# A change to a kernel

A Trainium2 kernel in raw Bass. Each change is traced through the code before it is run; then its result is given, and at the end why.

## The inputs

The reference program's inputs, by name, type and shape:

~~~text
x: float32 [16, 224, 512]
ctx_768: float32 [16, 750, 384]
L0_xattn_Wq: float32 [512, 512]
L0_xattn_bq: float32 [512]
L0_xattn_Wk: float32 [512, 384]
L0_xattn_bk: float32 [512]
L0_xattn_Wv: float32 [512, 384]
L0_xattn_bv: float32 [512]
L0_xattn_Wo: float32 [512, 512]
L0_xattn_bo: float32 [512]
L0_ffn_w1: float32 [8, 512, 256]
L0_ffn_b1: float32 [8, 256]
L0_ffn_w2: float32 [8, 256, 512]
L0_ffn_b2: float32 [8, 512]
L0_ffn_centroids: float32 [8, 512]
L0_ffn_w_route: float32 [8, 512]
~~~

## The kernel

This version passes the check below. Parts that the changes do not touch are left out, as marked.

~~~python
from contextlib import ExitStack
import concourse.bass as bass
from concourse import mybir
F32 = mybir.dt.float32
F32R = mybir.dt.float32r
ALU = mybir.AluOpType
ACT = mybir.ActivationFunctionType
AX = mybir.AxisListType
P = 128
B, NQ, D = 16, 224, 512
NKV, C = 750, 384
H, HD = 16, 32
SCALE = 1.0 / float(HD) ** 0.5
EPS = 1e-5
DC, CC = D // P, C // P
QT, QP = 2, NQ // 2
# ... lines 17 to 21 left out
KHALF = ((0, 376), (376, 374))
# ... lines 23 to 26 left out
RSQRT_STEPS = 12
SCRATCH = {}
def rsqrt(dve, done, before, src, eps, guard, v, y, tmp, first=0, last=RSQRT_STEPS):
    steps = [lambda: dve.tensor_scalar(v, src, eps, None, guard),
             lambda: dve.tensor_scalar(y.bitcast(I32), v.bitcast(I32), 1, None, ALU.logical_shift_right),
             lambda: dve.tensor_scalar(y.bitcast(I32), y.bitcast(I32), -1.0, RSQRT_SEED, ALU.mult, ALU.add)]
    for _ in range(3):
        steps += [lambda: dve.tensor_tensor(out=tmp, in0=y, in1=y, op=ALU.mult),
                  lambda: dve.scalar_tensor_tensor(out=tmp, in0=tmp, scalar=-0.5, in1=v, op0=ALU.mult, op1=ALU.mult),
                  lambda: dve.scalar_tensor_tensor(out=y, in0=tmp, scalar=1.5, in1=y, op0=ALU.add, op1=ALU.mult)]
    assert len(steps) == RSQRT_STEPS
    for n in range(first, last):
        if n:
            dve.wait_ge(done, before + n)
        steps[n]().then_inc(done, 1)
    if last == RSQRT_STEPS:
        dve.wait_ge(done, before + last)
# ... lines 44 to 46 left out
        eng.wait_ge(semaphore, n)
GROUPS = B * NG
SB, MB = 2, 3
# ... lines 50 to 56 stand in the diff
NORM_EPS2 = 1e-24
FT = E * DE // P
TB = 512
NB = B * NQ // TB
TILES = (2 * B * NQ + E * (P - 1)) // P
LC = TILES + 1
DUMP = B * NQ
W_PIECES = 2 * E
ACT_EARLY = E + 3
XG, YO = 6, 4
# ... lines 67 to 69 left out
WIDE = D + 4
# ... lines 71 to 95 left out
def expert_phase(nc, x1_d, w1, b1, w2, b2, centroids, w_route, ident_d, gates_dram, out):
    x, ctxT, wqT, bq, wkT, bk, wvT, bv, woT, bo, ident, x1 = SCRATCH["attention"]
    with ExitStack() as es:
        start = -(-nc.sbuf_base // 32) * 32
        es.enter_context(nc.sbuf_tensor("arena", [P, (nc.sbuf_top - start) // 4 - 8], F32))
        def region(at):
            here = [at]
            def take(name, shape, dt=F32):
                offset, size = here[0], 2 if dt == F16 else 4
                for n in shape[1:]:
                    size *= n
                here[0] += -(-size // 32) * 32
                return nc.alloc_sbuf_tensor_at(name, shape, dt, offset=offset)
            return take, here
        def sem(name):
            return es.enter_context(nc.semaphore(name))
        rows = nc.dram_tensor("rows_d", (2 * DUMP + YO, WIDE), F32, kind="Internal").ap()
        sb, here = region(start)
# ... lines 114 to 134 left out
        oT_h, oT_l = sb("oT_h", [P, OS, NQ], F32R), sb("oT_l", [P, OS, NQ], F32R)
        zone_y = here[0]
        bo_s = sb("bo_s", [P, D])
        x_res = sb("x_res", [P, QT, D])
        y_T = sb("y_T", [P, DC, NQ])
        o_s = sb("o_s", [P, NQ])
        rw = sb("rw", [P, DC, 2 * E])
        mneg = sb("mneg", [XU, P], F32R)
        here[0] = zone_end = max(here[0], zone_c + 4 * E * D + 2 * (2 * TT * P + TT * LC))
        bq_s, bk_s, bv_s = sb("bq_s", [P, NG]), sb("bk_s", [P, NG]), sb("bv_s", [P, NG])
        id_s = sb("id_s", [P, P])
        lgs = sb("lgs", [P, TT, E])
        ones, own, mx = sb("ones", [P, HD]), sb("own", [P, GH]), sb("mx", [P, XU])
        stats, mv = sb("stats", [P, QT, 6]), sb("mv", [P, QT, 2])
        ve, rstd, rtmp = sb("ve", [P, QT]), sb("rstd", [P, QT]), sb("rtmp", [P, QT])
# ... lines 150 to 155 stand in the diff
        in_a, end_a = region(start)
        w1_h, w1_l = in_a("w1_h", [P, E, DC, DE], F32R), in_a("w1_l", [P, E, DC, DE], F32R)
        b1_hl, ones_r = in_a("b1_hl", [P, E, DE], F32R), in_a("ones_r", [P, P], F32R)
# ... lines 159 to 161 left out
        assert end_a[0] <= last_at
        table_t, table_x = in_a("table_t", [P, LC], I32), in_a("table_x", [P, LC], I32)
        which, which_i = in_a("which", [1, LC]), in_a("which_i", [1, LC], I32)
        count, tiles_f = in_a("count", [P, E], I32), in_a("tiles_f", [P, E])
        ends, bases = in_a("ends", [P, E]), in_a("bases", [P, E])
        need = in_a("need", [1, YO, LC], I32)
        low, high = in_a("low", [P, 2, TT], F16), in_a("high", [P, 2, TT], F16)
        above = in_a("above", [P, LC])
        empty, slot_f, later = in_a("empty", [P, LC]), in_a("slot_f", [P, LC]), in_a("later", [P, LC])
        assert end_a[0] <= zone_b
# ... lines 172 to 178 stand in the diff
        b1_th, b1_tl = in_q("b1_th", [2 * E, P], F32R), in_q("b1_tl", [2 * E, P], F32R)
# ... lines 180 to 188 stand in the diff
        totals_at = end_t[0]
        run, prod, slot = in_t("run", [P, E, 2 * TT]), in_t("prod", [P, E, 2 * TT]), in_t("slot", [P, E, 2 * TT])
        after_totals = end_t[0]
        spot, spot_i, low_i = in_t("spot", [P, 2, TT]), in_t("spot_i", [P, 2, TT], I32), in_t("low_i", [P, 2, TT], I32)
        row16, tile16 = in_t("row16", [P, P, CHUNK], F16), in_t("tile16", [P, LC, TT], F16)
        hot_tok1 = in_t("hot_tok1", [P, LC, TT], F16)
        assert end_t[0] <= zone_c
# ... lines 196 to 204 stand in the diff
        xTs = in_c("xTs", [P, 2, 2, DC, P], F32R)
        y_out = in_c("y_out", [P, YO, D])
        assert end_c[0] <= zone_end
        in_h, end_h = region(xTs_at)
        hot_row, hot_tok0 = in_h("hot_row", [P, 2 * CHUNKS, P, CHUNK], F16), in_h("hot_tok0", [P, LC, TT], F16)
        hot_tok = (hot_tok0, hot_tok1)
        assert end_h[0] <= zone_end
        S = es.enter_context(nc.psum_tensor("S", [P, SB, 512], F32))
        X = es.enter_context(nc.psum_tensor("X", [P, 2, 512], F32))
        O = es.enter_context(nc.psum_tensor("O", [P, 512], F32))
# ... lines 215 to 224 left out
        r_in, cent_ss, newton_c, cent_done = sem("r_in"), sem("cent_ss"), sem("newton_c"), sem("cent_done")
        y_stat, y_var, newton2, yn_done = sem("y_stat"), sem("y_var"), sem("newton2"), sem("yn_done")
        lg_copied = sem("lg_copied")
# ... lines 228 to 245 left out
        gate_out, need_done, safe = sem("gate_out"), sem("need_done"), sem("safe")
        ew_in = [sem(f"ew_in{n}") for n in range(W_PIECES)]
        ew_hi, ew_lo = sem("ew_hi"), sem("ew_lo")
        route, gap_exp = sem("route"), sem("gap_exp")
        place, sums_full = sem("place"), sem("sums_full")
        col_done, row_done, hot_used = sem("col_done"), sem("row_done"), sem("hot_used")
        table_step, table_done, which_done = sem("table_step"), sem("table_done"), sem("which_done")
        g_in = [sem(f"g_in{n}") for n in range(XG)]
# ... lines 254 to 257 left out
        added = [sem(f"added{n}") for n in range(YO)]
# ... lines 259 to 265 left out
        rc = y_T[:].rearrange("p c n -> p (c n)")[0:2 * E, 0:D]
# ... lines 267 to 273 left out
        def bank_of(kind, n):
            return M[:, UNITS[kind, n][0], :]
        def wait_full(eng, kind, n):
            bank, count = UNITS[kind, n]
            eng.wait_ge(misc_full[bank], count + 1)
        def wait_free(eng, kind, n):
            bank, count = UNITS[kind, n]
            eng.wait_ge(misc_free[bank], count + 1)
        def freed(kind, n):
            return misc_free[UNITS[kind, n][0]]
        def residual_of(b):
            return x_ln if b == B - 1 else x_res
# ... lines 286 to 292 stand in the diff
            return pe.matmul(out, lhs[1], rhs[0], start=False, stop=last)
        gates_of = rows[0:2 * DUMP, D:WIDE].rearrange("(t p i) d -> i p t d", p=QP, i=2)
        pieces = [(w1[e].rearrange("(c p) n -> p c n", p=P), w1_h[:, e], w1_l[:, e]) for e in range(E)]
        pieces += [(w2[e].rearrange("(c p) n -> p c n", p=P), w2_h[:, e], w2_l[:, e]) for e in range(E)]
        XT, HP, Y = S, X, M[:, 0:2, :]
        def ht(i):
            return M[:, 2, :] if i % 2 else O
        with nc.Block() as block:
            @block.sync
            def _(sp):
                def load_w(n, dst, src):
                    sp.dma_start(dst.rearrange("p (c n) -> p c n", n=D),
# ... lines 305 to 313 left out
                def load_res(b):
# ... lines 315 to 321 left out
                    sp.dma_start(x_res[0:QP, :, :], xv[b]).then_inc(res_in, 16)
                def store_x1(b):
                    for qt in range(QT):
                        wait_free(sp, f"O{qt}", b)
                    sp.dma_start(x1v[b], residual_of(b)[0:QP, :, :]).then_inc(x1_out, 16)
                def store_xn(b):
                    sp.wait_ge(yn_done, QT * (b + 1))
                    for i in range(2):
                        sp.dma_start(xnv[b, i], x_res[0:QP, :, :]).then_inc(xn_out, 16)
# ... lines 331 to 404 left out
                wait_full(sp, "O1", B - 1)
# ... lines 406 to 410 left out
                sp.wait_ge(need_done, 1)
# ... lines 412 to 417 left out
                for n in range(YO):
                    sp.wait_ge(added[n], 16 * (len(range(n, TILES, YO)) + 1))
            @block.gpsimd
            def _(pool):
                def ctx_lo_part(b, c):
# ... lines 423 to 425 left out
                    pool.tensor_tensor(out=ctx_l[:, c, :], in0=ctx_r[:, c, :], in1=ctx_h[:, c, :],
                                       op=ALU.subtract).then_inc(ctx_lo, 1)
                def add_step(g, i):
# ... lines 429 to 434 left out
                    if i == 0:
                        if g >= 2:
                            wait_full(pool, "den", g - 2)
                        pool.tensor_tensor(out=total, in0=tiles[0], in1=tiles[1], op=ALU.add).then_inc(sum_step, 1)
                    else:
                        pool.wait_ge(sum_step, 5 * g + i)
                        pool.tensor_tensor(out=total, in0=total, in1=tiles[half], op=ALU.add).then_inc(sum_step, 1)
# ... lines 442 to 445 left out
                def add_bo(b):
# ... lines 447 to 452 left out
                    for qt in range(QT):
                        x = residual_of(b)[0:QP, qt, :]
                        pool.tensor_tensor(out=x, in0=x, in1=bo_s[0:QP, :], op=ALU.add).then_inc(bo_added, 1)
                def ln_rsqrt(b):
# ... lines 457 to 459 left out
                    pool.wait_ge(ln_var, QT * (b + 1))
                    if b:
                        pool.wait_ge(xn_done, QT * b)
                    pool.tensor_scalar(ve[0:QP, :], mv[0:QP, :, 1], EPS, None, ALU.add).then_inc(newton, 1)
# ... lines 464 to 471 left out
                    pool.tensor_scalar(rtmp[0:QP, :], rtmp[0:QP, :], -0.5, 1.5, ALU.mult, ALU.add).then_inc(newton, 1)
# ... lines 473 to 476 left out
                def y_rsqrt(b):
# ... lines 478 to 480 left out
                    v, y, tmp, off = ve2[0:QP, :], rstd2[0:QP, :], rtmp2[0:QP, :], shift2[0:QP, :]
# ... lines 482 to 498 left out
                    sq, ln = square[0:QP, :], length[0:QP, :]
# ... lines 500 to 535 left out
                def after(g):
# ... lines 537 to 557 left out
                    pool.tensor_tensor(out=token16[:, :], in0=token[:, :], in1=upper_half[:, :], op=ALU.add).then_inc(made, 1)
                def first(g, b):
# ... lines 560 to 590 left out
                def gather(i):
                    if i >= XG:
                        pool.wait_ge(t_full, i - XG + 1)
                        pool.wait_ge(y_done, i - XG + 1)
                    pool.indirect_dma_start(out=xg[:, i % XG, :], out_offset=None, in_=rows,
                                            in_offset=bass.IndirectOffsetOnAxis(ap=table_x[:, i:i + 1], axis=0)
                                            ).then_inc(g_in[i % XG], 16)
                def add_rows(i):
# ... lines 599 to 601 left out
                    pool.indirect_dma_start(out=out[:, :],
                                            out_offset=bass.IndirectOffsetOnAxis(ap=table_t[:, i:i + 1], axis=0),
                                            in_=y_out[:, i % YO, :], in_offset=None, bounds_check=DUMP - 1,
                                            oob_is_err=False, compute_op=ALU.add).then_inc(added[i % YO], 16)
# ... lines 606 to 621 left out
            def _(act):
                def w_split(dst, raw, scale, n):
                    act.wait_ge(w_in[n], 16)
                    act.activation(dst[:, :, :], raw.rearrange("p (c n) -> p c n", n=D), ACT.Copy,
                                   scale=scale).then_inc(w_hi, 1)
                def ctx_hi_part(b, c):
# ... lines 628 to 631 left out
                    act.activation(ctx_h[:, c, :], ctx_r[:, c, :], ACT.Copy).then_inc(ctx_hi, 1)
# ... lines 633 to 636 left out
                def ln_apply(b):
                    if b >= B:
                        return
                    act.wait_ge(newton, LN_STEPS * (b + 1))
                    for qt in range(QT):
                        act.activation(x_ln[0:QP, qt, :], x_ln[0:QP, qt, :], ACT.Identity, bias=shift[0:QP, qt:qt + 1],
                                       scale=rstd[0:QP, qt:qt + 1]).then_inc(xn_done, 1)
                def xT_part(b, i):
# ... lines 645 to 649 left out
                    act.activation(xT_h[:, 2 * i:2 * i + 2, :],
                                   bank_of(f"xT{i}", b)[:, 0:2 * NQ].rearrange("p (c n) -> p c n", c=2),
                                   ACT.Copy).then_inc(xT_hi, 1)
# ... lines 653 to 661 left out
                def q_apart(g):
# ... lines 663 to 667 left out
                    for j in range(GH):
                        act.activation(q_own[:, g % 2, j, :], qh_s[:, g % 2, :], ACT.Copy,
                                       scale=own[:, j:j + 1]).then_inc(own_done, 1)
                def k_hi(g, i):
                    if g >= GROUPS:
                        return
                    off, w = KHALF[i]
# ... lines 675 to 680 left out
                def v_out(b, kt):
# ... lines 682 to 690 left out
                    act.activation(v23[0:KP, b % 2, kt, :], bank[0:KP, 2 * P:4 * P],
                                   ACT.Copy).then_inc(freed(f"V{kt}", b), 1)
                def max_out(g):
# ... lines 694 to 698 left out
                    act.activation(mneg[:, :], bank_of("mT", g)[0:XU, 0:P], ACT.Copy, scale=-1.0).then_inc(freed("mT", g), 1)
# ... lines 700 to 710 left out
                def o_copy(g):
# ... lines 712 to 716 left out
                    act.activation(o_s[:, :], O[:, 0:NQ], ACT.Copy).then_inc(ocopy_done, 1)
                def o_hi(g):
# ... lines 719 to 721 left out
                    if g >= OS:
                        wait_full(act, "O1", (g - OS) // NG)
                    act.activation(oT_h[:, g % OS, :], o_s[:, :], ACT.Identity,
                                   bias=bv_s[:, g % NG:g % NG + 1]).then_inc(oh_done, 1)
                def y_apply(b):
                    if not 0 <= b < B:
                        return
                    act.wait_ge(newton2, shifted(b))
                    if b < B - 1:
                        act.wait_ge(x1_out, 16 * (b + 1))
# ... lines 732 to 740 stand in the diff
                    if b and i == 0:
                        wait_full(act, "lg1", b - 1)
                    wait_full(act, f"yT{i}", b)
                    act.activation(y_T[:, 2 * i:2 * i + 2, :],
                                   bank_of(f"yT{i}", b)[:, 0:2 * NQ].rearrange("p (c n) -> p c n", c=2),
                                   ACT.Copy).then_inc(freed(f"yT{i}", b), 1)
# ... lines 747 to 752 left out
                act.activation(squares, rc[0:E, :], ACT.Square, accum_out=css[:, :]).then_inc(cent_ss, 1)
                ln_apply(0)
                w_split(wq_h, raw_q, SCALE, 1)
                xT_part(0, 0)
# ... lines 757 to 762 stand in the diff
                act.wait_ge(consts, 4)
                def w_part(n):
                    src, hi, lo = pieces[n]
                    act.wait_ge(ew_in[n], 16)
                    act.activation(hi, lo.bitcast(F32), ACT.Copy).then_inc(ew_hi, 1)
                def after(g):
                    if g == GROUPS - 1:
# ... lines 770 to 782 stand in the diff
                            w_part(n)
                def first(g, b):
# ... lines 785 to 790 stand in the diff
                    exps(g, 2)
                    k_hi(g + 2, 1)
                    exps(g, 3)
# ... lines 794 to 851 left out
                def fourth(g, b):
# ... lines 853 to 863 left out
                    exps(g, 4)
                    exps(g, 5)
# ... lines 866 to 874 stand in the diff
                    exps(g, 11)
                    max_out(g + 1)
                for g in range(-2, GROUPS + LAST):
                    (first, second, third, fourth)[g % NG](g, g // NG)
# ... lines 879 to 881 left out
                def x_high(i):
# ... lines 883 to 885 left out
                    act.activation(xTs[:, 0, i % 2, :, :], XT[:, i % 2, :].rearrange("p (c n) -> p c n", n=P),
                                   ACT.Copy).then_inc(xh_done, 1)
# ... lines 888 to 892 left out
                def h_high(i):
# ... lines 894 to 896 left out
                    act.activation(hTs[:, 0, i % 2, :, :], ht(i)[:, 0:DE].rearrange("p (c n) -> p c n", n=P),
                                   ACT.Copy).then_inc(hh_done, 1)
                def y_scale(i):
                    act.wait_ge(y_read, i + 1)
                    act.wait_ge(added[i % YO], 16 * (i // YO + 1))
                    act.wait_ge(g_in[i % XG], 16 * (i // XG + 1))
                    act.activation(y_out[:, i % YO, :], y_raw[:, i % 2, :], ACT.Identity,
                                   scale=xg[:, i % XG, D:D + 1]).then_inc(y_done, 1)
# ... lines 905 to 917 left out
            def _(dve):
                def w_rest(dst, hi, raw, scale, n):
                    dve.wait_ge(w_hi, n + 1)
                    dve.scalar_tensor_tensor(out=dst[:, :, :], in0=raw.rearrange("p (c n) -> p c n", n=D),
                                             scalar=scale, in1=hi[:, :, :], op0=ALU.mult,
                                             op1=ALU.subtract).then_inc(w_lo, 1)
                def ln_stats(b):
# ... lines 925 to 927 left out
                    if b:
                        dve.wait_ge(newton, LN_STEPS * b)
                    for qt in range(QT):
                        dve.bn_stats(stats[0:QP, qt, :], x_ln[0:QP, qt, :]).then_inc(ln_stat, 1)
                    dve.wait_ge(ln_stat, QT * (b + 1))
# ... lines 933 to 935 left out
                def xT_rest(b, i):
# ... lines 937 to 939 left out
                    dve.tensor_tensor(out=xT_l[:, 2 * i:2 * i + 2, :],
                                      in0=bank_of(f"xT{i}", b)[:, 0:2 * NQ].rearrange("p (c n) -> p c n", c=2),
                                      in1=xT_h[:, 2 * i:2 * i + 2, :], op=ALU.subtract).then_inc(freed(f"xT{i}", b), 1)
                def q_lo(g):
# ... lines 944 to 946 left out
                    dve.scalar_tensor_tensor(out=ql_s[:, g % 2, :], in0=bank_of("Q", g)[:, 0:NQ],
                                             scalar=bq_s[:, g % NG:g % NG + 1], in1=qh_s[:, g % 2, :], op0=ALU.add,
                                             op1=ALU.subtract).then_inc(freed("Q", g), 1)
                def k_lo(g, i):
                    if g >= GROUPS:
                        return
                    off, w = KHALF[i]
                    dve.wait_ge(kh_done, 2 * g + i + 1)
                    dve.scalar_tensor_tensor(out=kl_s[:, g % 2, off:off + w], in0=bank_of(f"K{i}", g)[:, 0:w],
                                             scalar=bk_s[:, g % NG:g % NG + 1], in1=kh_s[:, g % 2, off:off + w],
                                             op0=ALU.add, op1=ALU.subtract).then_inc(freed(f"K{i}", g), 1)
                def maximum(g, u):
# ... lines 959 to 963 left out
                    dve.tensor_reduce(mx[:, u:u + 1], X[:, :, 0:HALF[0][1]], AX.XY, ALU.max).then_inc(max_done, 1)
                def invert(g):
# ... lines 966 to 969 left out
                    dve.reciprocal(den, den).then_inc(inverted, 1)
                def normalise(g):
# ... lines 972 to 975 left out
                    dve.tensor_tensor(out=o_s[:, :], in0=o_s[:, :], in1=bank_of("den", g)[:, 0:NQ],
                                      op=ALU.mult).then_inc(freed("den", g), 1)
                def o_lo(g):
# ... lines 979 to 981 left out
                    dve.scalar_tensor_tensor(out=oT_l[:, g % OS, :], in0=o_s[:, :], scalar=bv_s[:, g % NG:g % NG + 1],
                                             in1=oT_h[:, g % OS, :], op0=ALU.add, op1=ALU.subtract).then_inc(ol_done, 1)
                def residual(b, qt):
                    if not 0 <= b < B:
                        return
                    wait_full(dve, f"O{qt}", b)
                    dve.wait_ge(bo_added, QT * b + qt + 1)
                    x = residual_of(b)[0:QP, qt, :]
# ... lines 990 to 1027 stand in the diff
                    both = bank_of(f"lg{qt}", b)[0:QP, 0:2 * E]
                    kept = lgs[0:QP, QT * b + qt, :]
                    dve.tensor_copy(kept, both[:, E:2 * E]).then_inc(lg_copied, 1)
                    dve.wait_ge(lg_copied, QT * b + qt + 1)
                    dve.scalar_tensor_tensor(out=kept, in0=both[:, 0:E], scalar=length[0:QP, qt:qt + 1], in1=kept,
                                             op0=ALU.mult, op1=ALU.add).then_inc(freed(f"lg{qt}", b), 1)
# ... lines 1034 to 1037 left out
                dve.wait_ge(c_in, 16 * C_LOADS)
                dve.tensor_scalar(bq_s[:, :], bq_s[:, :], SCALE, None, ALU.mult).then_inc(consts, 1)
                dve.tensor_reduce(own[:, :], id_s[:, :].rearrange("p (d j) -> p j d", j=GH), AX.X, ALU.add).then_inc(consts, 1)
# ... lines 1041 to 1046 stand in the diff
                w_rest(wv_l, wv_h, raw_v, 1.0, 2)
                w_rest(wo_l, wo_h, raw_o, 1.0, 3)
                def w_part(n):
                    src, hi, lo = pieces[n]
                    dve.wait_ge(ew_hi, n + 1)
# ... lines 1052 to 1069 stand in the diff
                    maximum(g + 1, 1)
                    maximum(g + 1, 2)
                    k_lo(g + 2, 0)
# ... lines 1073 to 1082 left out
                def second(g, b):
# ... lines 1084 to 1092 left out
                    invert(g - 1)
                    normalise(g - 1)
                    maximum(g + 1, 4)
# ... lines 1096 to 1101 stand in the diff
                    maximum(g + 1, 0)
                    q_lo(g + 2)
                    maximum(g + 1, 1)
# ... lines 1105 to 1135 left out
                lg, cd, ranks = lgs[0:QP, :, :], cand[0:QP, :, :], first_of[0:QP, :, :]
# ... lines 1137 to 1141 left out
                wait_free(dve, "lg1", B - 1)
                dve.tensor_reduce(m1, lg, AX.X, ALU.max).then_inc(route, 1)
                dve.wait_ge(route, 1)
                dve.tensor_tensor(out=cd, in0=lg, in1=over_e(m1), op=ALU.is_equal).then_inc(route, 1)
# ... lines 1146 to 1148 left out
                dve.tensor_reduce(bs, cd, AX.X, ALU.max).then_inc(route, 1)
# ... lines 1150 to 1152 left out
                dve.scalar_tensor_tensor(out=lg, in0=p1.bitcast(F32), scalar=MASKED, in1=lg, op0=ALU.mult,
                                         op1=ALU.add).then_inc(route, 1)
                dve.wait_ge(route, 6)
                dve.tensor_reduce(m2, lg, AX.X, ALU.max).then_inc(route, 1)
                dve.wait_ge(route, 7)
                dve.tensor_tensor(out=gp, in0=m2, in1=m1, op=ALU.subtract).then_inc(route, 1)
                dve.tensor_tensor(out=cd, in0=lg, in1=over_e(m2), op=ALU.is_equal).then_inc(route, 1)
# ... lines 1160 to 1162 left out
                dve.tensor_reduce(bs, cd, AX.X, ALU.max).then_inc(route, 1)
# ... lines 1164 to 1168 left out
                dve.tensor_scalar(g1, gp, 1.0, None, ALU.add).then_inc(route, 1)
                dve.wait_ge(route, 13)
                dve.reciprocal(g1, g1).then_inc(route, 1)
# ... lines 1172 to 1181 left out
                dve.tensor_tensor_scan(runs.rearrange("p e k -> p (e k)"), going[0:QP].rearrange("p e k -> p (e k)"), sums,
                                       0.0, ALU.mult, ALU.add).then_inc(place, 1)
                dve.wait_ge(place, 1)
                dve.tensor_scalar(count[0:QP], runs[:, :, 2 * TT - 1], float(P - 1), None, ALU.add).then_inc(place, 1)
                dve.wait_ge(place, 2)
                dve.tensor_scalar(count[0:QP], count[0:QP], 7, None, ALU.logical_shift_right).then_inc(place, 1)
                dve.wait_ge(place, 3)
                dve.tensor_copy(tiles_f[0:QP], count[0:QP]).then_inc(place, 1)
                dve.wait_ge(place, 4)
                dve.tensor_tensor_scan(ends_q, going[0:QP, 0:E, 1], tiles_f[0:QP], 0.0, ALU.mult, ALU.add).then_inc(place, 1)
                dve.wait_ge(place, 5)
                dve.tensor_tensor(out=bases_q, in0=ends_q, in1=tiles_f[0:QP], op=ALU.subtract).then_inc(place, 1)
                dve.wait_ge(place, 6)
                dve.scalar_tensor_tensor(out=prods, in0=bases_q.unsqueeze(2).broadcast_to([QP, E, 2 * TT]),
                                         scalar=float(P), in1=runs, op0=ALU.mult, op1=ALU.add).then_inc(place, 1)
                dve.wait_ge(place, 7)
                dve.tensor_tensor(out=slots, in0=prods, in1=behinds, op=ALU.subtract).then_inc(place, 1)
# ... lines 1199 to 1202 left out
                dve.tensor_reduce(spot[0:QP].rearrange("p i t -> p (i t)"), by_k(slots), AX.X, ALU.add).then_inc(place, 1)
# ... lines 1204 to 1208 left out
                dve.tensor_scalar(spot_i[0:QP], spot_i[0:QP], 7, None, ALU.logical_shift_right).then_inc(place, 1)
# ... lines 1210 to 1213 left out
                def find_columns(i):
                    if i:
                        dve.wait_ge(col_done, 2 * i)
                    dve.tensor_tensor(out=hot_eq[0:QP], in0=tile16[0:QP],
                                      in1=high[0:QP, i, :].unsqueeze(1).broadcast_to([QP, LC, TT]),
                                      op=ALU.is_equal).then_inc(col_done, 1)
                    dve.wait_ge(col_done, 2 * i + 1)
                    dve.tensor_tensor(out=hot_tok[i][0:QP], in0=hot_eq[0:QP],
                                      in1=token16[0:QP, :].unsqueeze(1).broadcast_to([QP, LC, TT]),
                                      op=ALU.mult).then_inc(col_done, 1)
                def find_rows(i, c):
                    tt, n = slice(CHUNK * c, CHUNK * (c + 1)), CHUNKS * i + c
                    dve.tensor_tensor(out=hot_row[0:QP, n], in0=row16[0:QP],
                                      in1=low[0:QP, i, tt].unsqueeze(1).broadcast_to([QP, P, CHUNK]),
                                      op=ALU.is_equal).then_inc(row_done, 1)
                dve.wait_ge(made, 12)
                dve.wait_ge(xn_out, 32 * B)
                for i in range(2):
                    find_columns(i)
                    for c in range(CHUNKS):
                        find_rows(i, c)
                dve.tensor_tensor(out=past[:, :, :], in0=iota[0:1, 0:LC].unsqueeze(2).broadcast_to([1, LC, E - 1]),
                                  in1=ends[0:1, 0:E - 1].unsqueeze(1).broadcast_to([1, LC, E - 1]),
                                  op=ALU.is_ge).then_inc(place, 1)
                dve.wait_ge(place, 16)
# ... lines 1239 to 1256 stand in the diff
                dve.tensor_scalar(later[:, :], seconds, 0.0, None, ALU.not_equal).then_inc(table_step, 1)
                dve.wait_ge(table_step, 1)
                dve.tensor_tensor(out=slot_f[:, :], in0=seconds, in1=slot_f[:, :], op=ALU.add).then_inc(table_step, 1)
                dve.wait_ge(table_step, 3)
                dve.tensor_scalar(empty[:, :], slot_f[:, :], 0.0, float(DUMP - HALF_TOKENS), ALU.is_equal,
# ... lines 1262 to 1264 left out
                dve.scalar_tensor_tensor(out=slot_f[:, :], in0=slot_f[:, :], scalar=float(HALF_TOKENS), in1=empty[:, :],
                                         op0=ALU.add, op1=ALU.add).then_inc(table_step, 1)
                dve.wait_ge(table_step, 6)
                dve.tensor_tensor(out=slot_f[:, :], in0=slot_f[:, :], in1=above[:, :], op=ALU.subtract).then_inc(table_step, 1)
                dve.wait_ge(table_step, 7)
                dve.tensor_copy(table_t[:, :], slot_f[:, :]).then_inc(table_step, 1)
                dve.scalar_tensor_tensor(out=table_x[:, :], in0=slot_f[:, :], scalar=2.0, in1=later[:, :],
# ... lines 1272 to 1278 stand in the diff
                    dve.tensor_tensor(out=xTs[:, 1, i % 2, :, :], in0=XT[:, i % 2, :].rearrange("p (c n) -> p c n", n=P),
                                      in1=xTs[:, 0, i % 2, :, :], op=ALU.subtract).then_inc(xl_done, 1)
                def h_low(i):
                    dve.wait_ge(hh_done, i + 1)
                    dve.tensor_tensor(out=hTs[:, 1, i % 2, :, :],
                                      in0=ht(i)[:, 0:DE].rearrange("p (c n) -> p c n", n=P),
                                      in1=hTs[:, 0, i % 2, :, :], op=ALU.subtract).then_inc(hl_done, 1)
                def expert_of(i):
                    return dve.value_load(which_i[0:1, i:i + 1], min_val=0, max_val=E - 1)
                def y_bias(i, e):
                    dve.wait_ge(y_full, i + 1)
                    if i >= 2:
                        dve.wait_ge(y_done, i - 1)
                    dve.tensor_tensor(out=y_raw[:, i % 2, :], in0=Y[:, i % 2, :], in1=b2_all[:, e, :],
                                      op=ALU.add).then_inc(y_read, 1)
# ... lines 1294 to 1300 stand in the diff
                    if i + 2 < TILES:
                        x_low(i + 2)
                    y_bias(i, e)
# ... lines 1304 to 1307 left out
            def _(pe):
# ... lines 1309 to 1313 left out
                def transpose_x(b, i):
# ... lines 1315 to 1317 left out
                    pe.wait_ge(xn_done, QT * (b + 1))
                    for c in range(2):
                        for qt in range(QT):
                            o = c * NQ + qt * QP
                            last = pe.transpose(out[:, o:o + QP], x_ln[0:QP, qt, P * (2 * i + c):P * (2 * i + c + 1)],
                                                id_s[0:QP, 0:QP])
                    last.then_inc(full, 1)
                def transpose_y(b, i):
# ... lines 1326 to 1337 stand in the diff
                    if not 0 <= b < B:
                        return
                    out, full = claim(f"lg{qt}", b)
# ... lines 1341 to 1343 left out
                    if qt == 0 and b == 0:
                        wait_free(pe, "rw", 0)
                    for c in range(DC):
                        last = pe.matmul(out[0:QP, 0:2 * E], y_T[:, c, QP * qt:QP * (qt + 1)], rw[:, c, :],
                                         start=c == 0, stop=c == DC - 1)
                    last.then_inc(full, 1)
                def project_k(g, i):
                    if g >= GROUPS:
                        return
                    off, w = KHALF[i]
# ... lines 1354 to 1402 left out
                def transpose_max(g):
# ... lines 1404 to 1407 left out
                    pe.transpose(out[0:XU, 0:P], mx[:, :], id_s[:, :]).then_inc(full, 1)
# ... lines 1409 to 1455 left out
                def project_o(b, qt, part):
                    if not 0 <= b < B:
                        return
                    if part == 0:
                        claim(f"O{qt}", b)
# ... lines 1461 to 1463 left out
                    out, full = M[:, UNITS[f"O{qt}", b][0], :], misc_full[UNITS[f"O{qt}", b][0]]
# ... lines 1465 to 1470 left out
                        last.then_inc(full, 1)
                pe.wait_ge(c_in, 16 * C_LOADS)
# ... lines 1473 to 1479 stand in the diff
                last.then_inc(full, 1)
                pe.wait_ge(w_lo, 1)
                pe.wait_ge(consts, 4)
                pe.wait_ge(cleared, 2)
                def after(g):
                    if g == GROUPS - 1:
                        pe.wait_ge(eb_in, 16)
                        pe.transpose(HP[0:2 * E, 0, 0:P], b1_s[:, :], id_s[:, :]).then_inc(b1_full, 1)
                def first(g, b):
# ... lines 1489 to 1629 left out
                for i in range(2):
                    pe.wait_ge(col_done, 2 * (i + 1))
# ... lines 1632 to 1637 left out
                def fold_x(i):
                    turn = i // XG + 1
                    pe.wait_ge(g_in[i % XG], 16 * turn)
# ... lines 1641 to 1731 left out
~~~

## The check

Each version is built for the chip and then run in the instruction-level simulator with its race detector on. The run must end, and the outputs must be finite and agree with the reference within bounds. A version can fail by a data race, a semaphore race, a deadlock, NaN or inf, wrong values, a read of memory that it has not written, or a refusal by the build. The simulator fills memory that was never written with NaN and refuses most reads of bytes that still belong to an earlier tile. The race detector takes semaphore waits and drains, with what follows from them, as order. Queue order serves between TensorE's matmuls and transposes, except in the row-tile case below; on another engine it does not order a compute instruction's write after an earlier compute instruction's read, whatever the distance. It also counts as data races, when nothing orders them, two engines on one PSUM bank and 32-partition quadrant, reads included; two matmuls from different row tiles of one tiling mode into one bank and quadrant; and two Pool instructions in which different Q7 cores both read or both write the same 16 partitions, the cores being counted from each operand's start partition. A wait on an engine's compute instruction covers its earlier compute instructions. Most reads of SBUF or PSUM bytes last written under another tensor's name are refused, padding included.

## Change 1, to the kernel above

~~~diff
--- before.py
+++ after.py
@@ -50,7 +50,7 @@
 OS = 5
 XU = GH * NQ // P
 LAST = 5
-LN_STEPS, Y_STEPS, LATE_STEPS = 8, 16, 2 * RSQRT_STEPS + 3
+LN_STEPS, Y_STEPS, LATE_STEPS = 8, 16, RSQRT_STEPS + 4
 LATE = B - 1
 E, DE = 8, 256
 TT = B * QT
@@ -150,6 +150,8 @@
         stats2, ve2, rstd2 = sb("stats2", [P, QT, 6]), sb("ve2", [P, QT]), sb("rstd2", [P, QT])
         rtmp2, shift2, mv2 = sb("rtmp2", [P, QT]), sb("shift2", [P, QT]), sb("mv2", [P, QT, 2])
         square, length = sb("square", [P, QT]), sb("length", [P, QT])
+        late_v, late_y, late_t = sb("late_v", [P, 2, QT]), sb("late_y", [P, 2, QT]), sb("late_t", [P, 2, QT])
+        rw_sum, rw_sums, pull = sb("rw_sum", [2 * E, 1]), sb("rw_sums", [P, 2 * E]), sb("pull", [P, 2 * E])
         css, cve, cinv, ctmp = sb("css", [E, 1]), sb("cve", [E, 1]), sb("cinv", [E, 1]), sb("ctmp", [E, 1])
         shift, power, settled = sb("shift", [P, QT]), sb("power", [P, QT]), sb("settled", [P, 1])
         assert here[0] <= nc.sbuf_top
@@ -172,7 +174,9 @@
         in_b, end_b = region(zone_b)
         w2_l, w2_h = in_b("w2_l", [P, E, 2, D], F32R), in_b("w2_h", [P, E, 2, D], F32R)
         after_w2 = end_b[0]
-        xg, y_raw = in_b("xg", [P, XG, WIDE]), in_b("y_raw", [P, 2, D])
+        xg = in_b("xg", [P, XG, WIDE])
+        y_raw_at = end_b[0]
+        y_raw = in_b("y_raw", [P, 2, D])
         hid, hTs = in_b("hid", [P, 2, DE]), in_b("hTs", [P, 2, 2, 2, P], F32R)
         assert end_b[0] <= zone_c
         in_q, end_q = region(q_own_at)
@@ -180,9 +184,7 @@
         assert end_q[0] <= q_own_at + GH * NQ * 4
         in_t, end_t = region(after_w2)
         zero, gate4 = in_t("zero", [YO, WIDE]), in_t("gate4", [P, TT, 2, 4])
-        first_of_at = end_t[0]
         first_of, cand = in_t("first_of", [P, TT, E]), in_t("cand", [P, TT, E])
-        most_at = end_t[0]
         most, runner, best, gap = (in_t(name, [P, TT]) for name in ("most", "runner", "best", "gap"))
         picks, behind, all_one = in_t("picks", [P, E, 2, TT], F32R), in_t("behind", [P, P], F32R), in_t("all_one", [P, P], F32R)
         going = in_t("going", [P, E, 2 * TT])
@@ -196,9 +198,9 @@
         in_e, end_e = region(totals_at)
         hot_eq = in_e("hot_eq", [P, LC, TT], F16)
         assert end_e[0] <= after_totals
-        in_p, end_p = region(first_of_at)
+        in_p, end_p = region(y_raw_at)
         past, landed = in_p("past", [1, LC, E - 1]), in_p("landed", [1, LC])
-        assert end_p[0] <= most_at
+        assert totals_at <= y_raw_at and end_p[0] <= after_totals
         in_c, end_c = region(zone_c)
         b2_all = in_c("b2_all", [P, E, D])
         xTs_at = end_c[0]
@@ -286,7 +288,7 @@
         def roots(b):
             return Y_STEPS * min(b, LATE) + LATE_STEPS * max(0, b - LATE)
         def shifted(b):
-            return roots(b) + (LN_STEPS if b < LATE else RSQRT_STEPS + 1)
+            return roots(b) + (LN_STEPS if b < LATE else LATE_STEPS)
         def split3(pe, out, lhs, rhs, first, last):
             pe.matmul(out, lhs[0], rhs[0], start=first, stop=False)
             pe.matmul(out, lhs[0], rhs[1], start=False, stop=False)
@@ -732,9 +734,10 @@
                     else:
                         act.wait_ge(xn_out, 32 * b)
                         wait_full(act, "yT1", b - 1)
+                    scales = rstd2[0:QP, :] if b < B - 1 else late_y[0:QP, 0, :]
                     for qt in range(QT):
                         act.activation(x_res[0:QP, qt, :], residual_of(b)[0:QP, qt, :], ACT.Identity, bias=shift2[0:QP, qt:qt + 1],
-                                       scale=rstd2[0:QP, qt:qt + 1]).then_inc(yn_done, 1)
+                                       scale=scales[:, qt:qt + 1]).then_inc(yn_done, 1)
                 def yT_part(b, i):
                     if not 0 <= b < B:
                         return
@@ -757,6 +760,7 @@
                 xT_part(0, 1)
                 w_split(wv_h, raw_v, 1.0, 2)
                 wait_full(act, "rw", 0)
+                act.activation(rw_sums[0:QP, :], bank_of("rw", 0)[0:QP, 2 * E * DC:2 * E * (DC + 1)], ACT.Copy)
                 act.activation(rw[:, :, :], bank_of("rw", 0)[:, 0:2 * E * DC].rearrange("p (c e) -> p c e", e=2 * E),
                                ACT.Copy).then_inc(freed("rw", 0), 1)
                 w_split(wo_h, raw_o, 1.0, 3)
@@ -770,13 +774,16 @@
                         act.wait_ge(b1_full, 1)
                         act.wait_ge(x_full, XU * GROUPS)
                         act.activation(b1_th[:, :], HP[0:2 * E, 0, 0:P], ACT.Copy).then_inc(b1_hi, 1)
+                        yT_part(B - 2, 0)
+                        yT_part(B - 2, 1)
+                        w_part(1)
                     if g == GROUPS:
                         act.wait_ge(kst_in[1], 48 * (GROUPS // 2))
                         act.wait_ge(qst_in[1], 48 * (GROUPS // 2))
                         act.wait_ge(pv_done, 3 * GROUPS)
                         wait_full(act, "den", GROUPS - 1)
                         act.wait_ge(b1_both, 32)
-                        for n in range(ACT_EARLY):
+                        for n in range(4, ACT_EARLY):
                             w_part(n)
                     if g == GROUPS + NG - 1:
                         for n in range(ACT_EARLY, W_PIECES):
@@ -785,6 +792,9 @@
                     q_hi(g + 2)
                     q_apart(g + 2)
                     o_copy(g - 1)
+                    if g == GROUPS:
+                        w_part(2)
+                        w_part(3)
                     exps(g, 0)
                     k_hi(g + 2, 0)
                     exps(g, 1)
@@ -866,9 +876,15 @@
                     v_out(b + 1, 3)
                     exps(g, 6)
                     exps(g, 7)
-                    y_apply(b - 1)
-                    yT_part(b - 1, 0)
-                    yT_part(b - 1, 1)
+                    if b < B:
+                        y_apply(b - 1)
+                    if g == GROUPS - 1:
+                        w_part(0)
+                    else:
+                        yT_part(b - 1, 0)
+                        yT_part(b - 1, 1)
+                    if b == B:
+                        y_apply(b - 1)
                     exps(g, 8)
                     exps(g, 9)
                     exps(g, 10)
@@ -990,38 +1006,58 @@
                     dve.tensor_tensor(out=x, in0=bank_of(f"O{qt}", b)[0:QP, :], in1=x,
                                       op=ALU.add).then_inc(freed(f"O{qt}", b), 1)
                 def late_root(b):
-                    n, m = roots(b), mv2[0:QP, :, :]
-                    v, y, tmp, off = ve2[0:QP, :], rstd2[0:QP, :], rtmp2[0:QP, :], shift2[0:QP, :]
-                    sq, ln = square[0:QP, :], length[0:QP, :]
+                    n, var = roots(b), mv2[0:QP, :, 1]
+                    v, y, tmp = late_v[0:QP], late_y[0:QP], late_t[0:QP]
                     dve.wait_ge(y_var, QT * (b + 1))
                     dve.wait_ge(yn_done, QT * b)
-                    rsqrt(dve, newton2, n, m[:, :, 1], EPS, ALU.add, v, y, tmp)
-                    n += RSQRT_STEPS
-                    dve.scalar_tensor_tensor(out=off, in0=m[:, :, 0], scalar=-1.0, in1=y, op0=ALU.mult,
-                                             op1=ALU.mult).then_inc(newton2, 1)
-                    wait_free(dve, "lg1", b - 1)
-                    dve.tensor_tensor(out=sq, in0=m[:, :, 1], in1=y, op=ALU.mult).then_inc(newton2, 1)
+                    dve.tensor_scalar(v[:, 0, :], var, EPS, None, ALU.add).then_inc(newton2, 1)
+                    dve.wait_ge(newton2, n + 1)
+                    dve.reciprocal(tmp[:, 0, :], v[:, 0, :]).then_inc(newton2, 1)
                     dve.wait_ge(newton2, n + 2)
-                    dve.scalar_tensor_tensor(out=sq, in0=sq, scalar=float(D), in1=y, op0=ALU.mult,
-                                             op1=ALU.mult).then_inc(newton2, 1)
+                    dve.tensor_tensor(out=tmp[:, 0, :], in0=var, in1=tmp[:, 0, :], op=ALU.mult).then_inc(newton2, 1)
                     dve.wait_ge(newton2, n + 3)
-                    rsqrt(dve, newton2, n + 3, sq, NORM_EPS2, ALU.max, v, ln, tmp)
+                    dve.tensor_scalar(v[:, 1, :], tmp[:, 0, :], float(D), NORM_EPS2, ALU.mult, ALU.max).then_inc(newton2, 1)
+                    rsqrt(dve, newton2, n + 3, None, None, None, v, y, tmp, first=1)
+                    dve.scalar_tensor_tensor(out=shift2[0:QP, :], in0=mv2[0:QP, :, 0], scalar=-1.0, in1=y[:, 0, :],
+                                             op0=ALU.mult, op1=ALU.mult).then_inc(newton2, 1)
+                def y_stats_half(b, qt):
+                    if b:
+                        dve.wait_ge(newton2, roots(b))
+                    wait_free(dve, f"O{qt}", b)
+                    dve.bn_stats(stats2[0:QP, qt, :], residual_of(b)[0:QP, qt, :]).then_inc(y_stat, 1)
                 def y_stats(b):
                     if not 0 <= b < B:
                         return
                     if b:
                         dve.wait_ge(newton2, roots(b))
-                    for qt in range(QT):
-                        wait_free(dve, f"O{qt}", b)
-                        dve.bn_stats(stats2[0:QP, qt, :], residual_of(b)[0:QP, qt, :]).then_inc(y_stat, 1)
+                    for qt in range(b == B - 1, QT):
+                        y_stats_half(b, qt)
                     dve.wait_ge(y_stat, QT * (b + 1))
                     dve.tensor_copy(settled[:, :], ones[:, 0:1])
                     for qt in range(QT):
                         dve.bn_aggr(mv2[0:QP, qt, :], stats2[0:QP, qt, :]).then_inc(y_var, 1)
                     if b >= LATE:
                         late_root(b)
+                def last_logits(qt):
+                    wait_full(dve, f"lg{qt}", B - 1)
+                    dve.wait_ge(newton2, roots(B))
+                    n = QT * (B - 1) + 2 * qt
+                    raw, kept = bank_of(f"lg{qt}", B - 1)[0:QP, 0:2 * E], lgs[0:QP, QT * (B - 1) + qt, :]
+                    dve.scalar_tensor_tensor(out=pull[0:QP, :], in0=rw_sums[0:QP, :], scalar=mv2[0:QP, qt, 0:1], in1=raw,
+                                             op0=ALU.mult, op1=ALU.subtract).then_inc(lg_copied, 1)
+                    dve.wait_ge(lg_copied, n + 1)
+                    dve.tensor_scalar(pull[0:QP, :], pull[0:QP, :], late_y[0:QP, 0, qt:qt + 1], -1.0, ALU.mult,
+                                      ALU.mult).then_inc(lg_copied, 1)
+                    dve.wait_ge(lg_copied, n + 2)
+                    dve.scalar_tensor_tensor(out=kept, in0=pull[0:QP, 0:E], scalar=late_y[0:QP, 1, qt:qt + 1],
+                                             in1=pull[0:QP, E:2 * E], op0=ALU.mult, op1=ALU.add
+                                             ).then_inc(freed(f"lg{qt}", B - 1), 1)
+                    wait_free(dve, f"lg{qt}", B - 1)
                 def keep_logits(b, qt):
                     if not 0 <= b < B:
+                        return
+                    if b == B - 1:
+                        last_logits(qt)
                         return
                     wait_full(dve, f"lg{qt}", b)
                     dve.wait_ge(newton2, roots(b + 1))
@@ -1041,6 +1077,8 @@
                 dve.wait_ge(cent_ss, 1)
                 rsqrt(dve, newton_c, 0, css[:, :], NORM_EPS2, ALU.max, cve[:, :], cinv[:, :], ctmp[:, :])
                 dve.tensor_scalar(rc[0:E, :], rc[0:E, :], cinv[:, 0:1], None, ALU.mult).then_inc(cent_done, 1)
+                dve.wait_ge(cent_done, 1)
+                dve.tensor_reduce(rw_sum[:, :], rc[:, :], AX.X, ALU.add).then_inc(cent_done, 1)
                 w_rest(wq_l, wq_h, raw_q, SCALE, 1)
                 xT_rest(0, 0)
                 xT_rest(0, 1)
@@ -1052,18 +1090,17 @@
                     dve.tensor_tensor(out=lo, in0=lo.bitcast(F32), in1=hi, op=ALU.subtract).then_inc(ew_lo, 1)
                 def after(g):
                     if g == GROUPS - 1:
+                        w_part(0)
                         dve.wait_ge(b1_hi, 1)
                         dve.tensor_tensor(out=b1_tl[:, :], in0=HP[0:2 * E, 0, 0:P], in1=b1_th[:, :],
                                           op=ALU.subtract).then_inc(b1_lo, 1)
                     if g == GROUPS:
-                        for n in range(6):
+                        for n in range(1, 4):
                             w_part(n)
                     if g == GROUPS + 2:
                         dve.wait_ge(made, 8)
                         dve.tensor_scalar(behind[:, :], iota[:, :], float(DUMP + 1), lane[:, 0:1], ALU.add,
                                           ALU.is_le).then_inc(masks, 1)
-                        for n in range(6, 10):
-                            w_part(n)
                 def first(g, b):
                     maximum(g + 1, 0)
                     q_lo(g + 2)
@@ -1096,6 +1133,10 @@
                     o_lo(g - 1)
                     maximum(g + 1, 5)
                     residual(b - 1, 0)
+                    if g == GROUPS + 1:
+                        y_stats_half(B - 1, 0)
+                        w_part(4)
+                        w_part(5)
                     maximum(g + 1, 6)
                     residual(b - 1, 1)
                 def third(g, b):
@@ -1239,18 +1280,6 @@
                 dve.tensor_reduce(which[:, :], past[:, :, :], AX.X, ALU.add).then_inc(place, 1)
                 dve.wait_ge(place, 17)
                 dve.tensor_copy(which_i[:, :], which[:, :]).then_inc(which_done, 1)
-                dve.tensor_tensor(out=past[:, :, :], in0=past[:, :, :],
-                                  in1=tiles_f[0:1, 0:E - 1].unsqueeze(1).broadcast_to([1, LC, E - 1]),
-                                  op=ALU.mult).then_inc(place, 1)
-                dve.wait_ge(place, 18)
-                dve.tensor_reduce(landed[:, :], past[:, :, :], AX.X, ALU.add).then_inc(place, 1)
-                dve.wait_ge(place, 19)
-                for n in range(YO):
-                    dve.tensor_scalar(need[:, n, :], landed[:, :], float(YO - 1 - n), None, ALU.add).then_inc(place, 1)
-                dve.wait_ge(place, 19 + YO)
-                dve.tensor_scalar(need[:, :, :], need[:, :, :], 2, None, ALU.logical_shift_right).then_inc(place, 1)
-                dve.wait_ge(place, 20 + YO)
-                dve.tensor_scalar(need[:, :, :], need[:, :, :], 16.0, 16.0, ALU.mult, ALU.add).then_inc(need_done, 1)
                 dve.wait_ge(hot_used, 2 * CHUNKS)
                 firsts, seconds = ht(0)[:, 0:LC], ht(1)[:, 0:LC]
                 dve.tensor_copy(slot_f[:, :], firsts).then_inc(table_step, 1)
@@ -1272,7 +1301,19 @@
                                          op0=ALU.mult, op1=ALU.add).then_inc(table_step, 1)
                 dve.wait_ge(table_step, 9)
                 dve.tensor_copy(settled[:, :], ones[:, 0:1]).then_inc(table_done, 1)
-                for n in range(10, W_PIECES):
+                dve.tensor_tensor(out=past[:, :, :], in0=past[:, :, :],
+                                  in1=tiles_f[0:1, 0:E - 1].unsqueeze(1).broadcast_to([1, LC, E - 1]),
+                                  op=ALU.mult).then_inc(place, 1)
+                dve.wait_ge(place, 18)
+                dve.tensor_reduce(landed[:, :], past[:, :, :], AX.X, ALU.add).then_inc(place, 1)
+                dve.wait_ge(place, 19)
+                for n in range(YO):
+                    dve.tensor_scalar(need[:, n, :], landed[:, :], float(YO - 1 - n), None, ALU.add).then_inc(place, 1)
+                dve.wait_ge(place, 19 + YO)
+                dve.tensor_scalar(need[:, :, :], need[:, :, :], 2, None, ALU.logical_shift_right).then_inc(place, 1)
+                dve.wait_ge(place, 20 + YO)
+                dve.tensor_scalar(need[:, :, :], need[:, :, :], 16.0, 16.0, ALU.mult, ALU.add).then_inc(need_done, 1)
+                for n in range(6, 11):
                     w_part(n)
                 def x_low(i):
                     dve.wait_ge(xh_done, i + 1)
@@ -1294,7 +1335,10 @@
                 dve.wait_ge(which_done, 1)
                 x_low(0)
                 e = expert_of(0)
+                w_part(11)
                 x_low(1)
+                for n in range(12, W_PIECES):
+                    w_part(n)
                 h_low(0)
                 dve.wait_ge(b2_in, 16)
                 for i in range(TILES):
@@ -1326,12 +1370,18 @@
                     if not 0 <= b < B:
                         return
                     out, full = claim(f"yT{i}", b)
-                    pe.wait_ge(yn_done, QT * (b + 1))
+                    source = x_res
+                    if b == B - 1:
+                        source = residual_of(b)
+                        wait_free(pe, "O0", b)
+                        wait_free(pe, "O1", b)
+                    else:
+                        pe.wait_ge(yn_done, QT * (b + 1))
                     for c in range(2):
                         for qt in range(QT):
                             o = c * NQ + qt * QP
                             last = pe.transpose(out[:, o:o + QP],
-                                                x_res[0:QP, qt, P * (2 * i + c):P * (2 * i + c + 1)],
+                                                source[0:QP, qt, P * (2 * i + c):P * (2 * i + c + 1)],
                                                 id_s[0:QP, 0:QP])
                     last.then_inc(full, 1)
                 def logits(b, qt):
@@ -1473,7 +1523,9 @@
                 transpose_x(0, 0)
                 transpose_x(0, 1)
                 out, full = claim("rw", 0)
-                pe.wait_ge(cent_done, 1)
+                pe.wait_ge(cent_done, 2)
+                pe.matmul(out[0:QP, 2 * E * DC:2 * E * (DC + 1)], rw_sum[:, :].broadcast_to([2 * E, QP]), id_s[0:2 * E, 0:2 * E],
+                          start=True, stop=True)
                 for c in range(DC):
                     last = pe.transpose(out[:, 2 * E * c:2 * E * (c + 1)], rc[:, P * c:P * (c + 1)],
                                         id_s[0:2 * E, 0:2 * E])
~~~

### Trace

1. Hunks, in the diff's order.
- `LATE_STEPS` goes from 27 to 16.
- New SBUF tiles `late_v/late_y/late_t`, `rw_sum/rw_sums/pull`.
- `y_raw_at` is recorded; `first_of_at` and `most_at` go; `past`, `landed` move to `y_raw_at`.
- `shifted` uses `LATE_STEPS` for the last batch.
- ACT: `y_apply` takes its scale from `late_y` for the last batch, `rw_sums` is copied out of bank "rw", and `w_part(0..3)`, `yT_part`, `y_apply` change place.
- DVE: `late_root` is rewritten, with `y_stats_half`, `last_logits` and a second `cent_done` increment. `w_part` calls are spread out, and the `need` chain moves behind `table_done`.
- PE: `transpose_y` reads `residual_of(b)` for the last batch, and a matmul of `rw_sum` joins bank "rw".

2. `late_root` counts. From n = roots(15): the add gives n+1, the reciprocal n+2, the product n+3, `v[:, 1, :]` n+4. Then `rsqrt(..., n + 3, ..., first=1)` runs steps 1 to 11. Its first wait is n+4 and its last is n+15, and 11 increments reach n+15. `shift2` makes n+16 = n + `LATE_STEPS`. Each dependent step has its wait. Both halves of `v` are written before step 1 reads the full [112,2,2]. The value D·var/(var+EPS) equals the old var·y²·D.

3. `last_logits` algebra. `pull` = mean·sum − raw, then times −rstd, giving rstd·(raw − mean·sum). `kept` = length·first half + second half, as before. `lg_copied` stands at 30 after batch 14. For qt=0, n=30 and the waits are 31 and 32; for qt=1, n=32 and the waits are 33 and 34. Is `pull` overwritten for qt=1 while still read? The closing `wait_free(dve, f"lg{qt}", B - 1)` orders it. `late_y` and `mv2` are read after `newton2` >= roots(B).

4. The `rw_sum` path. DVE waits `cent_done` 1, reduces `rc` (16 partitions) and makes it 2, and PE waits for 2. The route-weight rows of `rc` were already reached by PE through `cent_done`, and DVE makes that count behind `cent_ss`. Matmul: K=16, M=112, N=16, output columns 64 to 79 of one bank. With identity as rhs, each row receives `rw_sum[j]`. The transposes that follow use columns 0 to 63 and the same low row tile. By the Trainium skill's PSUM page, `first_mm` clears bits and not data, so the sums survive. ACT copies partitions 0:112, all of them written. Its copy has no increment, but the next ACT instruction increments `freed("rw", 0)`, PE waits for that before the first logits, and DVE's `wait_full` on lg follows from it.

5. `transpose_y` for batch 15 reads `x_ln`, after `wait_free` of O0 and O1, hence after both residual adds. `y_apply(15)` writes `x_res` and only reads `x_ln`. Its branch's `act.wait_ge(xn_out, 32 * b)` and `wait_full(act, "yT1", b - 1)` cover the old reads of `x_res`. `y_stats_half(15, 0)` is called once early, and `range(b == B - 1, QT)` then does qt=1 only, so `y_stat` still reaches 32.

6. Space. The new persistent tiles take 3·32 + 32 + 64 + 64 = 256 bytes; the total cannot be formed from the printed lines. For the moved pair, offsets run from `after_w2`. `xg` is 6·516·4 = 12384, so `y_raw_at` = 12384. The `in_t` tiles before the totals: `zero` 2080, `gate4` 1024, `first_of` and `cand` 2048, four small ones 512, `picks` 2048, `behind` and `all_one` 1024, `going` 2048. So `totals_at` = 10784 and `after_totals` = 10784 + 3·2048 = 16928. TILES = 8184 // 128 = 63 and LC = 64. `past` takes 64·7·4 = 1792, bytes 12384 to 14176, and `landed` runs to 14432. Both asserts hold.

7. Who else owns bytes 12384 to 14176? `run` and `prod` do, and so does `hot_eq`, at `region(totals_at)`: 64·32·2 = 4096 bytes, 10784 to 14880. All of `past` lies inside `hot_eq`. `run` and `prod` are last used in the `place` chain before `find_columns`; waits up to 7 are printed and later ones are left out. `hot_eq` needs its own walk.

8. DVE walk. `find_columns(0)`: writes `hot_eq` (`col_done` 1), waits 1, reads it (`col_done` 2). The row finds follow. `find_columns(1)`: waits 2, writes `hot_eq` (3), waits 3, then `dve.tensor_tensor(out=hot_tok[i][0:QP], in0=hot_eq[0:QP], ...)` reads it and makes `col_done` 4. Then come CHUNKS calls of `find_rows(1, c)`, whose body is one `tensor_tensor` with `then_inc(row_done, 1)` and no wait. Next is `dve.tensor_tensor(out=past[:, :, :], ...)`, which writes partition 0, bytes 12384 to 14176. Does any DVE wait for `col_done` 4 stand between? The printed lines run unbroken from `def find_columns` to `dve.wait_ge(place, 16)`. `made` 12 and `xn_out` are waited before the loop, and `place` 16 only after the write. PE waits for `col_done` 4, but DVE takes nothing back from PE here.

9. So the write of `past` follows the read of `hot_eq` by queue order alone. The check does not take that as order on the vector engine, whatever the distance. The page on the vector engine describes a pipeline flush between ops, yet the check counts only waits and drains. In the old layout `past` lay over `first_of`, away from `hot_eq`, so no such pair existed. The reads overlap in partition 0 too, since `hot_eq[0:QP]` starts there.

10. The `need` chain after `table_done`: `past` is still intact, since `y_raw` is first written in `y_bias` later, and `xg` ends at 12384 where `past` begins. Its `place` counts 18 to 24 are unchanged. SP waits `need_done` 1, which is still incremented once.

11. Weight splits. ACT runs 0, 1, 2, 3, then 4 to 10, then 11 to 15. DVE runs 0, 1 to 3, 4 and 5, 6 to 10, 11, 12 to 15. Both go in rising order, matching `ew_hi`. The load conditions for `ew_in[0]` and the PE order around the last groups are left out, so a cycle cannot be shown there.

12. Weighing. The unordered write of `past` over `hot_eq` holds on every schedule and rests on printed lines only. The hidden ordering of the early `w_part` calls is merely possible. The forecast is a data race on SBUF between `find_columns(1)` and the first write of `past`.

Verdict before the run: it fails with a data race (chance of passing: 8 in 100).

### Result

The version failed with a data race.

~~~text
RaceCondition: Single-core race (core 0)
WRITE(past_171) without proper synchronization with prior op READ(hot_eq_170) which is DVE instruction #1206, but this WRITE is only synchronized with DVE instructions through #1205.
Prior Instruction I-14180 : DVE TensorTensor wait:S[col_done]>=3 out=[dt.float16@hot_tok1_169_set:[[2048, 112], [1, 2048]]] in=[dt.float16@hot_eq_170_set:[[2048, 112], [1, 2048]], dt.float16@token16_125_set:[[32, 112], [0, 64], [1, 32]]] op=AluOpType.mult  update:S[col_done]++1
Current Instruction I-14185 : DVE TensorTensor out=[dt.float32@past_171_set:[[448, 1], [1, 448]]] in=[dt.float32@iota_122_set:[[128, 1], [1, 64], [0, 7]], dt.float32@ends_132_set:[[8, 1], [0, 64], [1, 7]]] op=AluOpType.is_ge  update:S[place]++1
~~~

## Trying a fix

Steps 7 to 9 found this fault: the `hot_eq` read is DVE #1206, I-14180, making `col_done` 4, while the `past` write, I-14185, is ordered only through #1205. A repair needs DVE to wait for that count before I-14185; moving `past` back would undo the new layout.

~~~diff
--- before.py
+++ after.py
@@ -1274,4 +1274,5 @@
                     for c in range(CHUNKS):
                         find_rows(i, c)
+                dve.wait_ge(col_done, 4)
                 dve.tensor_tensor(out=past[:, :, :], in0=iota[0:1, 0:LC].unsqueeze(2).broadcast_to([1, LC, E - 1]),
                                   in1=ends[0:1, 0:E - 1].unsqueeze(1).broadcast_to([1, LC, E - 1]),
~~~

`find_columns` increments `col_done` twice per call, so two calls give 4, and the last increment belongs to the racing read. DVE issued all four itself, so the wait cannot deadlock. It also covers `landed` and, later, `y_raw` against that read. No tile moves and no count changes. What remains is a fault hidden behind the first, most likely around the earlier `w_part` calls, whose loads are left out. A pass is more likely than not. Chance of passing: 80 in 100.

The patched version passed the check.

The pass confirms that the missing order behind `hot_eq` was the fault met and that no second one hid behind it in the simulator; the patched version was not run on a chip. The wait cures it and is not too strong: it asks for the racing read's own increment. The new layout stays. The try's word "needs" was too strict: a drain, or a wait for a later DVE increment such as the last `row_done`, would also have ordered the write. The forecast's worry about `w_part` rested on left-out lines, and no fault showed there.

## Why change 1 failed

The deciding rule is the check's: on the Vector engine only waits and drains, with what follows from them, order a write after an earlier read. Before the change `past` lay over `first_of` and `cand`, away from `hot_eq`, so this pair did not exist.

On a chip, harm is unlikely (not run). The Trainium skill's VectorE page says the next op does not start until the pipe is empty, though one that is not held starts earlier. It also says one intervening DVE op removed even a measured stale read, and `find_rows` ops stand between here. The failure thus rests on the checker's rule.

The trace in hindsight. Steps 7 to 9 decided it and hold against the code. Recounted: TILES 63, LC 64, `past` 1792 bytes, `late_root` 16 increments, `lg_copied` waits 31 to 34. Step 9's "over `first_of`" is incomplete: `first_of` has 1024 bytes, so `past` also reached into `cand`. Steps 7 and 11 rested partly on left-out lines. The pass of the patched version settles, in the simulator, step 11's open doubt about a cycle in the early `w_part` calls, and the unformed space total of step 6.

To carry over. When a buffer is moved onto bytes of another used earlier on the same queue, TensorE's apart, find the last read of the old owner and check that the first new write stands behind a drain, or a wait that covers that read: for its own increment or for one that follows from it, not just the one before it.
